# Two graph layers: gated message passing, then attention-weighted neighbour averaging

A Trainium2 kernel in raw Bass, and a series of changes to it. Each change is traced through the code, then its result is given.

The kernel runs in blocks, each giving the engines it uses their own instruction streams, with the ordering between engines written by hand through semaphores. In the two edge phases SP loads index chunks into `idx`, Pool gathers source rows into `got`, the vector engine builds one-hot matrices from `dl`, and the tensor engine multiplies the two (in the second phase after the scalar engine has weighted the one-hots) into `sum_ps`, which is added into a window of `sums`. Edges come in groups `g` of `GROUP` columns; each group runs a number of bodies read at run time, counted across groups by `k`, and each body subtracts `P` from `dl` to move to the next window of destinations. Between the edge phases a gated update, a normalisation and a projection run over `NQ` quads of four 112-node tiles. A last phase forms the means, normalises again and stores the result.

## The inputs

The reference program's inputs, by name, type and shape:

~~~text
x: float32 [6250, 128]
src: int32 [206250]
dst: int32 [206250]
edge_type_9: int32 [206250]
L0_gnn_W_msg: float32 [128, 128]
L0_gnn_b_msg: float32 [128]
L0_gnn_edge_embed: float32 [9, 128]
L0_gnn_W_ih: float32 [384, 128]
L0_gnn_W_hh: float32 [384, 128]
L0_gnn_b_ih: float32 [384]
L0_gnn_b_hh: float32 [384]
L1_gnn_fc_weight: float32 [128, 128]
L1_gnn_attn: float32 [1, 1, 128]
L1_gnn_eps: float32 [1]
~~~

## The kernel

This version passes the check below. Parts that the changes do not touch are left out, as marked.

~~~python
from contextlib import ExitStack, contextmanager
import concourse.bass as bass
from concourse import mybir
F32 = mybir.dt.float32
BF16 = mybir.dt.bfloat16
I32 = mybir.dt.int32
ALU = mybir.AluOpType
ACT = mybir.ActivationFunctionType
AX = mybir.AxisListType
RMAX = bass.bass_isa.ReduceOp.max
P = 128
CHUNK = 7
NC = 4
GROUP = CHUNK * NC
NODES = 112
QUAD = 4
LN_EPS = 1e-5
LEAK = 0.2
FAR = 1.0e6
def graph_layers(nc, x, src, dst, edge_type, W_msg, b_msg, edge_embed, W_ih, W_hh, b_ih, b_hh,
                 fc_weight, attn, eps, out):
    N, D = x.shape
    E = src.shape[0]
    NT = edge_embed.shape[0]
    assert D == P and W_ih.shape == (3 * D, D)
    NG = -(-E // (P * GROUP))
    TILES = NG * GROUP
    QN = QUAD * NODES
    NQ = 2 * (-(-N // (2 * QN)))
    NTL = NQ * QUAD
    NPAD = max(NTL * NODES, N + P)
    MAXB = NG * (-(-N // P))
    WIDE = max(NPAD, NTL * D)
    rows = nc.dram_tensor("rows", [NPAD, 2 * D], F32).ap()
    parts = nc.dram_tensor("parts", [NPAD, 3 * D], BF16).ap()
    with ExitStack() as whole:
        def sb(name, shape, dt, ctx=whole):
            return ctx.enter_context(nc.sbuf_tensor(name, shape, dt))
        def psum(name, shape, dt, ctx):
            return ctx.enter_context(nc.psum_tensor(name, shape, dt))
        def sem(name):
            return whole.enter_context(nc.semaphore(name))
        nodes = sb("nodes", [NODES, NTL, D], F32)
        work = sb("work", [P, WIDE], F32)
        sums = sb("sums", [P, NPAD], F32)
# ... lines 46 to 60 left out
        a_all = sb("a_all", [P, D], F32)
        c_x = sb("c_x", [NODES, 1], F32)
        ones = sb("ones", [NT, 1], F32)
        rdeg = sb("rdeg", [NODES, NTL], F32)
        stats = sb("stats", [NODES, QUAD, 6], F32)
        moments = sb("moments", [NODES, NTL, 2], F32)
        rstd = sb("rstd", [NODES, NTL], F32)
        dl = sb("dl", [P, GROUP], F32)
        idx = sb("idx", [P, NC, CHUNK], I32)
        chunk_begun = sem("chunk_begun")
        @contextmanager
        def every_body(eng, counter):
            eng.reg_mov(counter, 0)
            with eng.Fori(0, NG) as g:
                nw = eng.value_load(nwin_i[0:1, bass.ds(g, 1)], min_val=1, max_val=-(-N // P))
                with eng.Fori(0, nw) as j:
                    yield g, j, eng.snap(counter, min_val=0, max_val=MAXB)
                    eng.reg_add(counter, counter, 1)
        with ExitStack() as ph:
            dst_i = sb("dst_i", [P, TILES], I32, ph)
# ... lines 81 to 112 left out
            with nc.Block() as block:
                @block.sync
                def _(sp):
# ... lines 116 to 130 left out
                    if ft:
                        sp.dma_start(nodes[:, 0:ft, :], x[0:ft * NODES, :].rearrange("(t p) f -> p t f", p=NODES)
                                     ).then_inc(nodes_in, 16)
                    if fr:
                        sp.dma_start(nodes[0:fr, ft, :], x[ft * NODES:N, :]).then_inc(nodes_in, 16)
                    sp.wait_ge(zeros_done, 2)
                    for r in range(NTL * NODES, NPAD, P):
                        m = min(P, NPAD - r)
                        sp.dma_start(rows[r:r + m, :], work[0:m, 0:2 * D]).then_inc(pad_rows_out, 16)
                        sp.dma_start(parts[r:r + m, :], work[0:m, 0:3 * D // 2].bitcast(BF16)
                                     ).then_inc(pad_rows_out, 16)
                    if NPAD > NTL * NODES:
                        sp.wait_ge(pad_rows_out, 32 * (-(-(NPAD - NTL * NODES) // P)))
                    sp.wait_ge(edges_in, 16 * n_edge_dmas)
                    sp.wait_ge(nodes_in, 16 * n_node_dmas)
                @block.gpsimd
                def _(pool):
                    pool.iota(iota_i[:], pattern=[[1, P]], base=0, channel_multiplier=0).then_inc(iota_done, 1)
                    pool.memset(ident[:], 0.0).then_inc(zeroed, 1)
                    pool.wait_ge(zeroed, 1)
                    pool.affine_select(out=ident[:], in_=ident[:], compare_op=ALU.not_equal, fill=1.0, base=0,
                                       pattern=[[-1, P]], channel_multiplier=1).then_inc(select_done, 1)
                    pool.wait_ge(ext_done, 4)
                    pool.partition_all_reduce(ext_all[:], ext[:], P, RMAX).then_inc(ext_reduced, 1)
                @block.scalar
                def _(act):
                    act.dma_start(raw[:, 0, :], W_msg).then_inc(weights_in, 16)
                    act.dma_start(raw[:, 1, :], fc_weight).then_inc(weights_in, 16)
                    act.dma_start(raw[:, 2:5, :], W_ih.rearrange("(g h) k -> h g k", g=3)).then_inc(weights_in, 16)
                    act.dma_start(raw[:, 5:8, :], W_hh.rearrange("(g h) k -> h g k", g=3)).then_inc(weights_in, 16)
                    with nc.allow_non_contiguous_dma(reason="bias columns, 768 elements"):
                        act.dma_start(bih[:], b_ih.rearrange("(g h) -> h g", g=3)).then_inc(small_in, 16)
                        act.dma_start(bhh[:], b_hh.rearrange("(g h) -> h g", g=3)).then_inc(small_in, 16)
                    act.dma_start(table[:], edge_embed).then_inc(small_in, 16)
                    act.dma_start(bmsg[:], b_msg.rearrange("(o f) -> o f", o=1).to_broadcast([NT, D])
                                  ).then_inc(small_in, 16)
                    act.dma_start(a_all[:], attn.rearrange("a b f -> (a b) f").to_broadcast([P, D])
                                  ).then_inc(small_in, 16)
                    act.dma_start(c_x[:], eps.rearrange("(o f) -> o f", o=1).to_broadcast([NODES, 1])
                                  ).then_inc(small_in, 16)
                    act.wait_ge(w_turned, 8)
                    act.copy(wT[:, 0:4, :], w_ps[:, 0:4, :]).then_inc(w_copied, 1)
                    act.copy(wT[:, 4:8, :], w_ps[:, 4:8, :]).then_inc(w_copied, 1)
                @block.tensor
                def _(pe):
                    pe.wait_ge(weights_in, 64)
                    pe.wait_ge(select_done, 1)
                    for i in range(8):
                        pe.transpose(w_ps[:, i, :], raw[:, i, :], ident[:]).then_inc(w_turned, 1)
                @block.vector
                def _(dve):
# ... lines 182 to 184 left out
                    dve.memset(type_i[:, last], 0).then_inc(pads_done, 1)
                    dve.memset(nodes[:, ft:NTL, :], 0.0).then_inc(pads_done, 1)
                    dve.memset(work[:, 0:2 * D], 0.0).then_inc(zeros_done, 1)
                    dve.memset(sums[:], 0.0).then_inc(zeros_done, 1)
# ... lines 189 to 224 left out
        with ExitStack() as ph:
# ... lines 226 to 235 left out
            added = sem("added0")
            dl_done = sem("dl_done0")
            xt_done = sem("xt_done")
            xt_copied = sem("xt_copied")
            with nc.Block() as block:
                @block.sync
                def _(sp):
                    with every_body(sp, sp.alloc_register("k_sp0")) as (g, j, k):
                        for c in range(NC):
                            sp.wait_ge(summed, NC * k + c + 1)
                            sp.dma_start(idx[:, c, :], src_tab[:, bass.ds(g * GROUP + c * CHUNK, CHUNK)]
                                         ).then_inc(idx_in[c], 16)
                @block.gpsimd
                def _(pool):
                    with every_body(pool, pool.alloc_register("k_pool0")) as (g, j, k):
                        for c in range(NC):
                            pool.wait_ge(idx_in[c], 16 * k + 16)
                            pool.sem_inc(chunk_begun, 1)
                            for i in range(CHUNK):
                                pool.indirect_dma_start(
                                    got[:, c, i, :], None, x,
                                    bass.IndirectOffsetOnAxis(ap=idx[:, c, i:i + 1], axis=0)
                                ).then_inc(gathered[c], 16)
                @block.vector
                def _(dve):
                    dve.sem_inc(dl_done, 1)
                    count = dve.alloc_register("k_dve0")
                    dve.reg_mov(count, 0)
                    dve.sem_inc(added, 2)
                    where = dve.alloc_register("where_dve0")
                    with dve.Fori(0, NG) as g:
                        nw = dve.value_load(nwin_i[0:1, bass.ds(g, 1)], min_val=1, max_val=-(-N // P))
                        base = dve.value_load(first_i[0:1, bass.ds(g, 1)], min_val=0, max_val=N - 1)
                        dve.reg_mov(where, base)
                        dve.wait_ge(dl_done, dve.snap(count, min_val=0, max_val=MAXB) + g + 1)
                        dve.tensor_scalar(dl[:], dst_f[:, bass.ds(g * GROUP, GROUP)],
                                          first_f[:, bass.ds(g, 1)], None, ALU.subtract).then_inc(dl_done, 1)
                        with dve.Fori(0, nw) as j:
                            k = dve.snap(count, min_val=0, max_val=MAXB)
                            dve.wait_ge(dl_done, k + g + 2)
                            for c in range(NC):
                                dve.wait_ge(summed, NC * k + c + 1)
                                dve.tensor_tensor(
                                    kind[:, c, :, :],
                                    type_f[:, bass.ds(g * GROUP + c * CHUNK, CHUNK)].unsqueeze(2)
                                    .to_broadcast([P, CHUNK, NT]),
                                    iota_f[:, 0:NT].unsqueeze(1).to_broadcast([P, CHUNK, NT]), ALU.is_equal)
                                dve.tensor_tensor(
                                    hot[:, c, :, :],
                                    iota_f[:].unsqueeze(1).to_broadcast([P, CHUNK, P]),
                                    dl[:, c * CHUNK:(c + 1) * CHUNK].unsqueeze(2).to_broadcast([P, CHUNK, P]),
                                    ALU.is_equal).then_inc(hot_done, 1)
                            dve.wait_ge(hot_done, NC * k + NC)
                            dve.tensor_scalar(dl[:], dl[:], float(P), None, ALU.subtract).then_inc(dl_done, 1)
                            dve.wait_ge(summed, NC * k + 2 * NC)
                            dve.wait_ge(added, 2 * k + 2)
                            at = dve.snap(where, min_val=0, max_val=N - 1)
                            dve.tensor_tensor(sums[:, bass.ds(at, P)], sums[:, bass.ds(at, P)],
                                              sum_ps[:, 0:P], ALU.add).then_inc(added, 1)
                            dve.tensor_tensor(counts[:, bass.ds(at, P)], counts[:, bass.ds(at, P)],
                                              cnt_ps[0:NT, 0:P], ALU.add).then_inc(added, 1)
                            dve.reg_add(where, where, P)
                            dve.reg_add(count, count, 1)
                @block.scalar
                def _(act):
                    act.sem_inc(xt_copied, 1)
                    with act.Fori(0, NQ) as q:
                        act.wait_ge(xt_done, q + 1)
                        act.copy(work[:, bass.ds(q * QN, QN)], xt_ps[:, 0:QN]).then_inc(xt_copied, 1)
                @block.tensor
                def _(pe):
                    for q in range(NQ):
                        pe.wait_ge(xt_copied, q + 1)
                        for i in range(QUAD):
                            t = pe.transpose(xt_ps[:, i * NODES:(i + 1) * NODES],
                                             nodes[:, q * QUAD + i, :],
                                             ident[0:NODES, 0:NODES])
                        t.then_inc(xt_done, 1)
                    pe.sem_inc(summed, NC)
                    with every_body(pe, pe.alloc_register("k_pe0")) as (g, j, k):
                        pe.wait_ge(added, 2 * k + 2)
                        for c in range(NC):
                            pe.wait_ge(gathered[c], 16 * CHUNK * k + 16 * CHUNK)
                            pe.wait_ge(hot_done, NC * k + c + 1)
                            for i in range(CHUNK):
                                n = c * CHUNK + i
                                pe.matmul(cnt_ps[0:NT, 0:P], kind[:, c, i, :], hot[:, c, i, :],
                                          start=(n == 0), stop=(n == GROUP - 1))
                                mm = pe.matmul(sum_ps[:, 0:P], got[:, c, i, :], hot[:, c, i, :],
                                               start=(n == 0), stop=(n == GROUP - 1))
                            mm.then_inc(summed, 1)
        with ExitStack() as ph:
# ... lines 328 to 346 left out
            with nc.Block() as block:
                @block.tensor
                def _(pe):
                    pe.sem_inc(gates, 3)
                    with pe.Fori(0, NQ) as q:
                        cols = bass.ds(q * QN, QN)
                        pe.wait_ge(msg_copied, q + 1)
                        pe.matmul(msg_ps[:, 0:QN], wT[:, 0, :], sums[:, cols], start=True, stop=False)
                        pe.matmul(msg_ps[:, 0:QN], table[:], counts[:, cols], start=False, stop=True
                                  ).then_inc(msg_done, 1)
                        pe.wait_ge(z_done, q + 1)
                        pe.wait_ge(pre_done, 2 * q + 2)
                        pe.matmul(r_ps[:, 0:QN], wT[:, 5, :], work[:, cols], start=True, stop=False)
                        pe.matmul(z_ps[:, 0:QN], wT[:, 6, :], work[:, cols], start=True, stop=False)
                        pe.matmul(h_ps[:, 0:QN], wT[:, 7, :], work[:, cols], start=True, stop=True)
                        pe.wait_ge(msg_copied, q + 2)
                        pe.matmul(r_ps[:, 0:QN], wT[:, 2, :], msg[:], start=False, stop=True).then_inc(gates, 1)
                        pe.matmul(i_ps[:, 0:QN], wT[:, 4, :], msg[:], start=True, stop=True).then_inc(gates, 1)
                        pe.matmul(z_ps[:, 0:QN], wT[:, 3, :], msg[:], start=False, stop=True).then_inc(gates, 1)
                @block.scalar
                def _(act):
                    act.sem_inc(msg_copied, 1)
                    act.sem_inc(z_done, 1)
                    with act.Fori(0, NQ) as q:
                        act.wait_ge(msg_done, q + 1)
                        act.wait_ge(gates, 3 * q + 3)
                        act.copy(msg[:], msg_ps[:, 0:QN]).then_inc(msg_copied, 1)
                        act.wait_ge(gates, 3 * q + 4)
                        act.activation(r_s[:], r_ps[:, 0:QN], ACT.Sigmoid, bias=brz[:, 0:1]).then_inc(r_done, 1)
                        act.wait_ge(gates, 3 * q + 6)
                        act.wait_ge(y_done, 4 * q + 4)
                        act.activation(z_s[:], z_ps[:, 0:QN], ACT.Sigmoid, bias=brz[:, 1:2]).then_inc(z_done, 1)
                        act.wait_ge(pre_done, 2 * q + 4)
                        act.activation(n_s[:], t_s[:], ACT.Tanh, bias=bih[:, 2:3]).then_inc(n_done, 1)
                @block.vector
                def _(dve):
                    dve.sem_inc(pre_done, 2)
                    dve.sem_inc(y_done, 4)
                    with dve.Fori(0, NQ) as q:
                        cols = bass.ds(q * QN, QN)
                        dve.wait_ge(r_done, q + 1)
                        dve.wait_ge(gates, 3 * q + 5)
                        dve.scalar_tensor_tensor(out=t_s[:], in0=h_ps[:, 0:QN], scalar=bhh[:, 2:3], in1=r_s[:],
                                                 op0=ALU.add, op1=ALU.mult).then_inc(pre_done, 1)
                        dve.wait_ge(pre_done, 2 * q + 3)
                        dve.tensor_tensor(t_s[:], t_s[:], i_ps[:, 0:QN], ALU.add).then_inc(pre_done, 1)
                        dve.wait_ge(n_done, q + 1)
                        dve.wait_ge(z_done, q + 2)
                        dve.tensor_tensor(d_s[:], work[:, cols], n_s[:], ALU.subtract).then_inc(y_done, 1)
                        dve.wait_ge(y_done, 4 * q + 5)
                        dve.tensor_tensor(d_s[:], d_s[:], z_s[:], ALU.mult).then_inc(y_done, 1)
                        dve.wait_ge(y_done, 4 * q + 6)
                        dve.tensor_tensor(d_s[:], d_s[:], n_s[:], ALU.add).then_inc(y_done, 1)
                        dve.wait_ge(y_done, 4 * q + 7)
                        dve.tensor_tensor(work[:, cols], work[:, cols], d_s[:], ALU.add).then_inc(y_done, 1)
        with ExitStack() as ph:
# ... lines 403 to 405 left out
            y_copied = sem("y_copied")
            stats_done = sem("stats_done")
            aggr_done = sem("aggr_done")
            spread = sem("spread0")
            with nc.Block() as block:
                @block.tensor
                def _(pe):
                    for q in range(NQ):
                        pe.wait_ge(y_copied, q + 1)
                        for i in range(QUAD):
                            tile = q * QUAD + i
                            pe.matmul(deg_ps[:, tile:tile + 1], counts[:, tile * NODES:(tile + 1) * NODES],
                                      ones[:], start=True, stop=True)
                            t = pe.transpose(y_ps[:, i, :], work[:, tile * NODES:(tile + 1) * NODES], ident[:])
                        t.then_inc(y_turned, 1)
                @block.scalar
                def _(act):
                    act.sem_inc(y_copied, 1)
                    with act.Fori(0, NQ) as q:
                        act.wait_ge(y_turned, q + 1)
                        act.copy(nodes[:, bass.ds(q * QUAD, QUAD), :], y_ps[:]).then_inc(y_copied, 1)
                    act.wait_ge(spread, 1)
                    act.activation(rstd[:], rstd[:], ACT.Sqrt).then_inc(spread, 1)
                @block.vector
                def _(dve):
                    for q in range(NQ):
                        dve.wait_ge(y_copied, q + 2)
                        if q:
                            dve.wait_ge(aggr_done, QUAD * q)
                        for i in range(QUAD):
                            dve.bn_stats(stats[:, i, :], nodes[:, q * QUAD + i, :]).then_inc(stats_done, 1)
                        for i in range(QUAD):
                            dve.wait_ge(stats_done, QUAD * q + i + 1)
                            dve.bn_aggr(moments[:, q * QUAD + i, :], stats[:, i, :]).then_inc(aggr_done, 1)
                    dve.wait_ge(aggr_done, NTL)
                    dve.tensor_scalar(rstd[:], moments[:, :, 1], LN_EPS, None, ALU.add).then_inc(spread, 1)
                    dve.tensor_scalar(rdeg[:], deg_ps[:, 0:NTL], 1.0, None, ALU.max).then_inc(stats_done, 1)
                    dve.wait_ge(stats_done, NTL + 1)
                    dve.reciprocal(rdeg[:], rdeg[:])
                    dve.wait_ge(spread, 2)
                    dve.reciprocal(rstd[:], rstd[:])
        proj = work[0:NODES, 0:NTL * D].rearrange("p (t f) -> p t f", f=D)
        with ExitStack() as ph:
            f_s = sb("f_s", [P, 2, QN], F32, ph)
            rest = sb("rest", [NODES, 2, QUAD, D], F32, ph)
            split = sb("split", [NODES, 2, QUAD, 3, D], BF16, ph)
            f_ps = psum("f_ps", [P, 2, 512], F32, ph)
# ... lines 453 to 461 left out
            parts_out = [sem(f"parts_out{b}") for b in range(2)]
            rows_q = rows[0:NTL * NODES, :].rearrange("(t p) f -> p t f", p=NODES)
            parts_q = parts[0:NTL * NODES, :].rearrange("(t p) (s f) -> p t s f", p=NODES, s=3)
            with nc.Block() as block:
                @block.vector
                def _(dve):
                    with dve.Fori(0, NQ) as q:
                        for i in range(QUAD):
                            t = bass.ds(q * QUAD + i, 1)
                            dve.tensor_scalar(nodes[:, t, :].squeeze(1), nodes[:, t, :].squeeze(1),
                                              moments[:, t, 0], rstd[:, t], ALU.subtract, ALU.mult
                                              ).then_inc(normed, 1)
                    with dve.Fori(0, NQ // 2) as h:
                        for b in range(2):
                            q = h * 2 + b
                            pr = proj[:, bass.ds(q * QUAD, QUAD), :]
                            dve.wait_ge(p_copied, q + 3)
                            dve.wait_ge(parts_out[b], 16 * h + 16)
                            dve.tensor_copy(split[:, b, :, 0, :], pr).then_inc(cut, 1)
                            dve.wait_ge(cut, 4 * q + 1)
                            dve.tensor_tensor(rest[:, b, :, :], pr, split[:, b, :, 0, :], ALU.subtract
                                              ).then_inc(cut, 1)
                            dve.wait_ge(cut, 4 * q + 2)
                            dve.tensor_copy(split[:, b, :, 1, :], rest[:, b, :, :]).then_inc(cut, 1)
                            dve.wait_ge(cut, 4 * q + 3)
                            dve.tensor_tensor(split[:, b, :, 2, :], rest[:, b, :, :], split[:, b, :, 1, :],
                                              ALU.subtract).then_inc(cut, 1)
                @block.tensor
                def _(pe):
                    pe.sem_inc(p_done, 2)
                    for h in range(NQ // 2):
                        for b in range(2):
                            q = h * 2 + b
                            pe.wait_ge(normed, QUAD * q + QUAD)
                            pe.wait_ge(f_copied, q + 1)
                            for i in range(QUAD):
                                t = pe.transpose(f_ps[:, b, i * NODES:(i + 1) * NODES],
                                                 nodes[:, q * QUAD + i, :],
                                                 ident[0:NODES, 0:NODES])
                            t.then_inc(f_turned, 1)
                            pe.wait_ge(f_copied, q + 3)
                            pe.wait_ge(p_copied, q + 1)
                            for i in range(QUAD):
                                mm = pe.matmul(p_ps[:, b, i, :], f_s[:, b, i * NODES:(i + 1) * NODES], wT[:, 1, :],
                                               start=True, stop=True)
                            mm.then_inc(p_done, 1)
                @block.scalar
                def _(act):
                    act.sem_inc(f_copied, 2)
                    act.sem_inc(p_copied, 2)
                    with act.Fori(0, NQ // 2) as h:
                        for b in range(2):
                            q = h * 2 + b
                            act.wait_ge(f_turned, q + 1)
                            act.wait_ge(p_done, q + 1)
                            act.copy(f_s[:, b, :], f_ps[:, b, 0:QN]).then_inc(f_copied, 1)
                            act.wait_ge(p_done, q + 3)
                            act.copy(proj[:, bass.ds(q * QUAD, QUAD), :], p_ps[:, b, :, :]).then_inc(p_copied, 1)
                @block.sync
                def _(sp):
                    for b in range(2):
                        sp.sem_inc(parts_out[b], 16)
                    with sp.Fori(0, NQ // 2) as h:
                        for b in range(2):
                            q = h * 2 + b
                            t = bass.ds(q * QUAD, QUAD)
                            sp.wait_ge(normed, QUAD * q + QUAD)
                            sp.dma_start(rows_q[:, t, D:2 * D], nodes[:, t, :]).then_inc(feat_out, 16)
                            sp.wait_ge(p_copied, q + 3)
                            sp.dma_start(rows_q[:, t, 0:D], proj[:, t, :]).then_inc(proj_out, 16)
                            sp.wait_ge(cut, 4 * q + 4)
                            sp.dma_start(parts_q[:, t, :, :], split[:, b, :, :, :]).then_inc(parts_out[b], 16)
                    sp.wait_ge(feat_out, 16 * NQ)
                    sp.wait_ge(proj_out, 16 * NQ)
                    for b in range(2):
                        sp.wait_ge(parts_out[b], 16 * (NQ // 2) + 16)
        with ExitStack() as ph:
            got = sb("got1", [P, NC, CHUNK, 2 * D], F32, ph)
# ... lines 540 to 558 left out
            win_copied = sem("win_copied")
            dl_done = sem("dl_done1")
            hot_done = sem("hot_done1")
            turned = sem("turned")
# ... lines 563 to 575 left out
            with nc.Block() as block:
                @block.sync
                def _(sp):
                    count = sp.alloc_register("k_sp1")
                    sp.reg_mov(count, 0)
                    where = sp.alloc_register("where_sp1")
                    with sp.Fori(0, NG) as g:
                        nw = sp.value_load(nwin_i[0:1, bass.ds(g, 1)], min_val=1, max_val=-(-N // P))
                        base = sp.value_load(first_i[0:1, bass.ds(g, 1)], min_val=0, max_val=N - 1)
                        sp.reg_mov(where, base)
                        with sp.Fori(0, nw) as j:
                            k = sp.snap(count, min_val=0, max_val=MAXB)
                            at = sp.snap(where, min_val=0, max_val=N - 1)
                            sp.wait_ge(win_copied, k + 1)
                            sp.dma_start(win_in[:].rearrange("p s f -> p (s f)"), parts[bass.ds(at, P), :]
                                         ).then_inc(win_loaded, 16)
                            for c in range(NC):
                                sp.wait_ge(summed, NC * k + c + 1)
                                sp.dma_start(idx[:, c, :], src_tab[:, bass.ds(g * GROUP + c * CHUNK, CHUNK)]
                                             ).then_inc(idx_in[c], 16)
                            sp.reg_add(where, where, P)
                            sp.reg_add(count, count, 1)
                @block.gpsimd
                def _(pool):
                    with every_body(pool, pool.alloc_register("k_pool1")) as (g, j, k):
                        for c in range(NC):
                            pool.wait_ge(idx_in[c], 16 * k + 16)
                            pool.sem_inc(chunk_begun, 1)
                            for i in range(CHUNK):
                                pool.indirect_dma_start(
                                    got[:, c, i, :], None, rows,
                                    bass.IndirectOffsetOnAxis(ap=idx[:, c, i:i + 1], axis=0)
                                ).then_inc(gathered[c], 16)
                @block.vector
                def _(dve):
                    def one_hot(c, k):
                        dve.wait_ge(whot_done, NC * k + c + 1)
                        dve.tensor_tensor(
                            hot[:, c, :, :],
                            iota_f[:].unsqueeze(1).to_broadcast([P, CHUNK, P]),
                            dl[:, c * CHUNK:(c + 1) * CHUNK].unsqueeze(2).to_broadcast([P, CHUNK, P]),
                            ALU.is_equal).then_inc(hot_done, 1)
                    def add_body(at, k):
                        dve.wait_ge(summed, NC * k + NC)
                        dve.tensor_tensor(sums[:, bass.ds(at, P)], sums[:, bass.ds(at, P)],
                                          sum_ps[:, 0:P], ALU.add).then_inc(added, 1)
                    dve.memset(sums[:], 0.0).then_inc(bank_zero, 1)
                    dve.memset(sum_ps[:, 0:P], 0.0).then_inc(bank_zero, 1)
                    dve.wait_ge(bank_zero, 2)
                    dve.sem_inc(q_done, 2)
                    dve.sem_inc(dl_done, 1)
                    count = dve.alloc_register("k_dve1")
                    dve.reg_mov(count, 0)
                    where = dve.alloc_register("where_dve1")
                    before = dve.alloc_register("before_dve1")
                    dve.reg_mov(before, 0)
                    with dve.Fori(0, NG) as g:
                        nw = dve.value_load(nwin_i[0:1, bass.ds(g, 1)], min_val=1, max_val=-(-N // P))
                        base = dve.value_load(first_i[0:1, bass.ds(g, 1)], min_val=0, max_val=N - 1)
                        dve.reg_mov(where, base)
                        dve.wait_ge(dl_done, dve.snap(count, min_val=0, max_val=MAXB) + g + 1)
                        dve.tensor_scalar(dl[:], dst_f[:, bass.ds(g * GROUP, GROUP)],
                                          first_f[:, bass.ds(g, 1)], None, ALU.subtract).then_inc(dl_done, 1)
                        with dve.Fori(0, nw) as j:
                            k = dve.snap(count, min_val=0, max_val=MAXB)
                            dve.wait_ge(dl_done, k + g + 2)
                            one_hot(0, k)
                            one_hot(1, k)
                            for c in range(NC):
                                n = NC * k + c
                                el = got[:, c, :, 0:D]
                                er = er_ps[:, c % 2, 0:CHUNK * D].rearrange("p (i f) -> p i f", f=D)
                                dve.wait_ge(gathered[c], 16 * CHUNK * k + 16 * CHUNK)
                                dve.wait_ge(er_done, n + NC + 1)
                                dve.tensor_tensor(s_s[:], el, er, ALU.add).then_inc(s_done, 1)
# ... lines 651 to 663 left out
                                mm.then_inc(e_done, 1)
                                if c == 0:
                                    add_body(dve.snap(before, min_val=0, max_val=N - 1), k)
                                dve.wait_ge(gate_done, n + 1)
                                dve.wait_ge(e_done, n + 1)
                                dve.tensor_tensor(eg_s[:, c, :], e_s[:, c, :], gate_s[:, c, :], ALU.mult
                                                  ).then_inc(eg_done, 1)
                            dve.wait_ge(hot_done, NC * k + NC)
                            dve.tensor_scalar(dl[:], dl[:], float(P), None, ALU.subtract).then_inc(dl_done, 1)
                            dve.reg_add(count, count, 1)
                            dve.reg_mov(before, dve.snap(where, min_val=0, max_val=N - 1))
                            dve.reg_add(where, where, P)
                    add_body(dve.snap(before, min_val=0, max_val=N - 1), dve.snap(count, min_val=0, max_val=MAXB))
                @block.scalar
                def _(act):
                    def copy_hot(c, k):
                        n = NC * k + c
                        act.wait_ge(turned, n + 1)
                        act.wait_ge(er_done, n + NC - 1)
                        act.copy(hot_t[:, c % 2, :, :],
                                 hot_ps[:, c % 2, 0:CHUNK * P].rearrange("p (i e) -> p i e", e=P)
                                 ).then_inc(hot_copied, 1)
                    act.sem_inc(win_copied, 1)
                    act.sem_inc(hot_copied, 2)
                    act.sem_inc(whot_done, NC)
                    with every_body(act, act.alloc_register("k_act1")) as (g, j, k):
                        act.wait_ge(win_loaded, 16 * k + 16)
                        act.wait_ge(er_done, NC * k + NC)
                        act.copy(win[:], win_in[:]).then_inc(win_copied, 1)
                        copy_hot(0, k)
                        for c in range(NC):
                            n = NC * k + c
                            if c + 1 < NC:
                                copy_hot(c + 1, k)
                            act.wait_ge(q_done, n + 3)
                            act.activation(gate_s[:, c, :], q_s[:, c, :], ACT.Sigmoid).then_inc(gate_done, 1)
                            act.wait_ge(eg_done, n + 1)
                            act.activation(w_s[:, c, :], eg_s[:, c, :], ACT.Sigmoid).then_inc(w_done, 1)
                            act.wait_ge(w_done, n + 1)
                            act.wait_ge(summed, n + NC - 1)
                            for i in range(CHUNK):
                                m = act.activation(whot[:, c % 2, i, :], hot[:, c, i, :], ACT.Copy,
                                                   scale=w_s[:, c, i:i + 1])
                            m.then_inc(whot_done, 1)
                @block.tensor
                def _(pe):
                    def turn(c, k):
                        n = NC * k + c
                        pe.wait_ge(hot_done, n + 1)
                        pe.wait_ge(hot_copied, n + 1)
                        for i in range(CHUNK):
                            t = pe.transpose(hot_ps[:, c % 2, i * P:(i + 1) * P], hot[:, c, i, :], ident_b[:])
                        t.then_inc(turned, 1)
                    def sum_chunk(c, k):
                        n = NC * k + c
                        if c == 0:
                            pe.wait_ge(added, k + 1)
                        pe.wait_ge(whot_done, n + NC + 1)
                        pe.wait_ge(gathered[c], 16 * CHUNK * k + 16 * CHUNK)
                        for i in range(CHUNK):
                            mm = pe.matmul(sum_ps[:, 0:P], got[:, c, i, D:2 * D], whot[:, c % 2, i, :],
                                           start=(c == 0 and i == 0), stop=(c == NC - 1 and i == CHUNK - 1))
                        mm.then_inc(summed, 1)
                    pe.sem_inc(er_done, NC)
                    pe.sem_inc(summed, NC)
                    with every_body(pe, pe.alloc_register("k_pe1")) as (g, j, k):
                        turn(0, k)
                        pe.wait_ge(win_copied, k + 2)
# ... lines 732 to 745 left out
        with ExitStack() as ph:
            mean_s = sb("mean_s", [NODES, QUAD, D], F32, ph)
            m_ps = psum("m_ps", [NODES, QUAD, D], F32, ph)
            m_turned = sem("m_turned")
            steps = sem("steps")
            spread = sem("spread1")
            finished = sem("finished")
            stored = sem("stored")
            S = 2 + 2 * QUAD
            with nc.Block() as block:
                @block.tensor
                def _(pe):
                    for q in range(NQ):
                        pe.wait_ge(steps, S * q + 1)
                        for i in range(QUAD):
                            tile = q * QUAD + i
                            t = pe.transpose(m_ps[:, i, :], sums[:, tile * NODES:(tile + 1) * NODES], ident[:])
                        t.then_inc(m_turned, 1)
                @block.scalar
                def _(act):
                    act.wait_ge(spread, 1)
                    act.activation(rstd[:], rstd[:], ACT.Sqrt).then_inc(spread, 1)
                @block.vector
                def _(dve):
                    dve.sem_inc(steps, 1)
                    for q in range(NQ):
                        t = slice(q * QUAD, (q + 1) * QUAD)
                        dve.wait_ge(m_turned, q + 1)
                        dve.wait_ge(steps, S * q + 1)
                        dve.tensor_tensor(mean_s[:], m_ps[:],
                                          rdeg[:, t].unsqueeze(2).to_broadcast([NODES, QUAD, D]), ALU.mult
                                          ).then_inc(steps, 1)
                        dve.wait_ge(steps, S * q + 2)
                        dve.scalar_tensor_tensor(out=nodes[:, t, :], in0=nodes[:, t, :], scalar=c_x[:],
                                                 in1=mean_s[:], op0=ALU.mult, op1=ALU.add).then_inc(steps, 1)
                        dve.wait_ge(steps, S * q + 3)
                        for i in range(QUAD):
                            dve.bn_stats(stats[:, i, :], nodes[:, q * QUAD + i, :]).then_inc(steps, 1)
                        for i in range(QUAD):
                            dve.wait_ge(steps, S * q + 4 + i)
                            dve.bn_aggr(moments[:, q * QUAD + i, :], stats[:, i, :]).then_inc(steps, 1)
                    dve.wait_ge(steps, S * NQ + 1)
                    dve.tensor_scalar(rstd[:], moments[:, :, 1], LN_EPS, None, ALU.add).then_inc(spread, 1)
                    dve.wait_ge(spread, 2)
                    dve.reciprocal(rstd[:], rstd[:]).then_inc(spread, 1)
                    dve.wait_ge(spread, 3)
                    with dve.Fori(0, NTL) as t:
                        one = bass.ds(t, 1)
                        dve.tensor_scalar(nodes[:, one, :].squeeze(1), nodes[:, one, :].squeeze(1),
                                          moments[:, one, 0], rstd[:, one], ALU.subtract, ALU.mult
                                          ).then_inc(finished, 1)
                @block.sync
                def _(sp):
                    at, n = 0, 0
                    while at < ft:
                        m = min(2 * QUAD, ft - at)
                        sp.wait_ge(finished, at + m)
                        sp.dma_start(out[at * NODES:(at + m) * NODES, :].rearrange("(t p) f -> p t f", p=NODES),
                                     nodes[:, at:at + m, :]).then_inc(stored, 16)
                        at, n = at + m, n + 1
                    if fr:
                        sp.wait_ge(finished, ft + 1)
                        sp.dma_start(out[ft * NODES:N, :], nodes[0:fr, ft, :]).then_inc(stored, 16)
                        n += 1
                    sp.wait_ge(stored, 16 * n)
_INS = ['x', 'src', 'dst', 'edge_type_9', 'L0_gnn_W_msg', 'L0_gnn_b_msg', 'L0_gnn_edge_embed', 'L0_gnn_W_ih',
        'L0_gnn_W_hh', 'L0_gnn_b_ih', 'L0_gnn_b_hh', 'L1_gnn_fc_weight', 'L1_gnn_attn', 'L1_gnn_eps']
def kernel(**inputs):
# ... lines 814 to 819 left out
    for name in _INS:
        a = _np.ascontiguousarray(inputs[name])
        arrays[f"in_{name}_dram"] = a
        args.append(nc.dram_tensor(f"in_{name}_dram", a.shape, _mybir.dt.from_np(a.dtype), kind="ExternalInput").ap())
    out = nc.dram_tensor("out_0_dram", inputs['x'].shape, _mybir.dt.float32, kind="ExternalOutput").ap()
# ... lines 825 to 828 left out
~~~

## The check

Each version is built for the chip and then run in the instruction-level simulator with its race detector on. The run must end, and the outputs must be finite and agree with the reference within bounds. A version can fail by a data race (a PSUM bank conflict among them), a semaphore race, a deadlock, NaN or inf, wrong values, a read of memory that it has not written, or a refusal by the build. The simulator fills memory that was never written with NaN and refuses most reads of bytes that still belong to an earlier tile.

## Change 1, to the kernel above

~~~diff
--- before.py
+++ after.py
@@ -67,7 +67,6 @@
         rstd = sb("rstd", [NODES, NTL], F32)
         dl = sb("dl", [P, GROUP], F32)
         idx = sb("idx", [P, NC, CHUNK], I32)
-        chunk_begun = sem("chunk_begun")
         @contextmanager
         def every_body(eng, counter):
             eng.reg_mov(counter, 0)
@@ -250,7 +249,6 @@
                     with every_body(pool, pool.alloc_register("k_pool0")) as (g, j, k):
                         for c in range(NC):
                             pool.wait_ge(idx_in[c], 16 * k + 16)
-                            pool.sem_inc(chunk_begun, 1)
                             for i in range(CHUNK):
                                 pool.indirect_dma_start(
                                     got[:, c, i, :], None, x,
@@ -258,7 +256,6 @@
                                 ).then_inc(gathered[c], 16)
                 @block.vector
                 def _(dve):
-                    dve.sem_inc(dl_done, 1)
                     count = dve.alloc_register("k_dve0")
                     dve.reg_mov(count, 0)
                     dve.sem_inc(added, 2)
@@ -267,12 +264,12 @@
                         nw = dve.value_load(nwin_i[0:1, bass.ds(g, 1)], min_val=1, max_val=-(-N // P))
                         base = dve.value_load(first_i[0:1, bass.ds(g, 1)], min_val=0, max_val=N - 1)
                         dve.reg_mov(where, base)
-                        dve.wait_ge(dl_done, dve.snap(count, min_val=0, max_val=MAXB) + g + 1)
+                        k0 = dve.snap(count, min_val=0, max_val=MAXB)
                         dve.tensor_scalar(dl[:], dst_f[:, bass.ds(g * GROUP, GROUP)],
                                           first_f[:, bass.ds(g, 1)], None, ALU.subtract).then_inc(dl_done, 1)
+                        dve.wait_ge(dl_done, k0 + g + 1)
                         with dve.Fori(0, nw) as j:
                             k = dve.snap(count, min_val=0, max_val=MAXB)
-                            dve.wait_ge(dl_done, k + g + 2)
                             for c in range(NC):
                                 dve.wait_ge(summed, NC * k + c + 1)
                                 dve.tensor_tensor(
@@ -287,6 +284,7 @@
                                     ALU.is_equal).then_inc(hot_done, 1)
                             dve.wait_ge(hot_done, NC * k + NC)
                             dve.tensor_scalar(dl[:], dl[:], float(P), None, ALU.subtract).then_inc(dl_done, 1)
+                            dve.wait_ge(dl_done, k + g + 2)
                             dve.wait_ge(summed, NC * k + 2 * NC)
                             dve.wait_ge(added, 2 * k + 2)
                             at = dve.snap(where, min_val=0, max_val=N - 1)
@@ -600,7 +598,6 @@
                     with every_body(pool, pool.alloc_register("k_pool1")) as (g, j, k):
                         for c in range(NC):
                             pool.wait_ge(idx_in[c], 16 * k + 16)
-                            pool.sem_inc(chunk_begun, 1)
                             for i in range(CHUNK):
                                 pool.indirect_dma_start(
                                     got[:, c, i, :], None, rows,
@@ -623,7 +620,6 @@
                     dve.memset(sum_ps[:, 0:P], 0.0).then_inc(bank_zero, 1)
                     dve.wait_ge(bank_zero, 2)
                     dve.sem_inc(q_done, 2)
-                    dve.sem_inc(dl_done, 1)
                     count = dve.alloc_register("k_dve1")
                     dve.reg_mov(count, 0)
                     where = dve.alloc_register("where_dve1")
@@ -633,12 +629,12 @@
                         nw = dve.value_load(nwin_i[0:1, bass.ds(g, 1)], min_val=1, max_val=-(-N // P))
                         base = dve.value_load(first_i[0:1, bass.ds(g, 1)], min_val=0, max_val=N - 1)
                         dve.reg_mov(where, base)
-                        dve.wait_ge(dl_done, dve.snap(count, min_val=0, max_val=MAXB) + g + 1)
+                        k0 = dve.snap(count, min_val=0, max_val=MAXB)
                         dve.tensor_scalar(dl[:], dst_f[:, bass.ds(g * GROUP, GROUP)],
                                           first_f[:, bass.ds(g, 1)], None, ALU.subtract).then_inc(dl_done, 1)
+                        dve.wait_ge(dl_done, k0 + g + 1)
                         with dve.Fori(0, nw) as j:
                             k = dve.snap(count, min_val=0, max_val=MAXB)
-                            dve.wait_ge(dl_done, k + g + 2)
                             one_hot(0, k)
                             one_hot(1, k)
                             for c in range(NC):
@@ -670,9 +666,10 @@
                                                   ).then_inc(eg_done, 1)
                             dve.wait_ge(hot_done, NC * k + NC)
                             dve.tensor_scalar(dl[:], dl[:], float(P), None, ALU.subtract).then_inc(dl_done, 1)
-                            dve.reg_add(count, count, 1)
+                            dve.wait_ge(dl_done, k + g + 2)
                             dve.reg_mov(before, dve.snap(where, min_val=0, max_val=N - 1))
                             dve.reg_add(where, where, P)
+                            dve.reg_add(count, count, 1)
                     add_body(dve.snap(before, min_val=0, max_val=N - 1), dve.snap(count, min_val=0, max_val=MAXB))
                 @block.scalar
                 def _(act):
@@ -768,8 +765,8 @@
                 @block.vector
                 def _(dve):
                     dve.sem_inc(steps, 1)
-                    for q in range(NQ):
-                        t = slice(q * QUAD, (q + 1) * QUAD)
+                    with dve.Fori(0, NQ) as q:
+                        t = bass.ds(q * QUAD, QUAD)
                         dve.wait_ge(m_turned, q + 1)
                         dve.wait_ge(steps, S * q + 1)
                         dve.tensor_tensor(mean_s[:], m_ps[:],
@@ -780,10 +777,12 @@
                                                  in1=mean_s[:], op0=ALU.mult, op1=ALU.add).then_inc(steps, 1)
                         dve.wait_ge(steps, S * q + 3)
                         for i in range(QUAD):
-                            dve.bn_stats(stats[:, i, :], nodes[:, q * QUAD + i, :]).then_inc(steps, 1)
+                            dve.bn_stats(stats[:, i, :], nodes[:, bass.ds(q * QUAD + i, 1), :].squeeze(1)
+                                         ).then_inc(steps, 1)
                         for i in range(QUAD):
                             dve.wait_ge(steps, S * q + 4 + i)
-                            dve.bn_aggr(moments[:, q * QUAD + i, :], stats[:, i, :]).then_inc(steps, 1)
+                            dve.bn_aggr(moments[:, bass.ds(q * QUAD + i, 1), :].squeeze(1), stats[:, i, :]
+                                        ).then_inc(steps, 1)
                     dve.wait_ge(steps, S * NQ + 1)
                     dve.tensor_scalar(rstd[:], moments[:, :, 1], LN_EPS, None, ALU.add).then_inc(spread, 1)
                     dve.wait_ge(spread, 2)
~~~

The change deletes `chunk_begun`, moves the `dl_done` waits from ahead of the next uses of `dl` to just after its writes without the initial increment, and makes the last phase's vector loop a `Fori`. Two things are to be checked: whether each `indirect_dma_start` still starts only after its `idx_in[c]` wait is met, and whether every `dl_done` threshold equals the number of `dl` writes issued by then.

In both edge phases `pool.wait_ge(idx_in[c], 16 * k + 16)` now stands directly ahead of the seven gathers that read `idx[:, c, i:i + 1]`. SP adds 16 per load of `idx[:, c, :]`, so the threshold counts every load through body `k`. The Trainium skill, "DMA: Bandwidth & Descriptors", states that the issuing sequencer makes a semaphore wait before dispatch. The deleted `pool.sem_inc(chunk_begun, 1)` held nothing back, so the gathers stay behind the wait.

Each group writes `dl` once with `tensor_scalar`, and each body subtracts once. After a group's first write the count is `k0 + g + 1`; after body `k` it is `k + g + 2`. With two bodies in group 0 the counts are 1, 2, 3, and group 1's first write makes 4 = 2 + 1 + 1. Every wait needs the newest write and precedes the next use of `dl`, while `dve.wait_ge(hot_done, NC * k + NC)` keeps the subtract behind the readers.

In the last phase each `Fori` pass adds 1 + 1 + 4 + 4 = 10 = `S` to `steps`, above the initial 1, so its thresholds hold too.

Verdict: it passes the check.

Result: the version passed the check.

## Change 2, on top of change 1

~~~diff
--- before.py
+++ after.py
@@ -426,19 +426,21 @@
                     act.activation(rstd[:], rstd[:], ACT.Sqrt).then_inc(spread, 1)
                 @block.vector
                 def _(dve):
-                    for q in range(NQ):
+                    dve.sem_inc(stats_done, QUAD)
+                    dve.sem_inc(aggr_done, QUAD)
+                    with dve.Fori(0, NQ) as q:
                         dve.wait_ge(y_copied, q + 2)
-                        if q:
-                            dve.wait_ge(aggr_done, QUAD * q)
+                        dve.wait_ge(aggr_done, QUAD * q + QUAD)
                         for i in range(QUAD):
-                            dve.bn_stats(stats[:, i, :], nodes[:, q * QUAD + i, :]).then_inc(stats_done, 1)
+                            dve.bn_stats(stats[:, i, :], nodes[:, bass.ds(q * QUAD + i, 1), :].squeeze(1)).then_inc(stats_done, 1)
                         for i in range(QUAD):
-                            dve.wait_ge(stats_done, QUAD * q + i + 1)
-                            dve.bn_aggr(moments[:, q * QUAD + i, :], stats[:, i, :]).then_inc(aggr_done, 1)
-                    dve.wait_ge(aggr_done, NTL)
+                            dve.wait_ge(stats_done, QUAD * q + QUAD + i + 1)
+                            dve.bn_aggr(moments[:, bass.ds(q * QUAD + i, 1), :].squeeze(1), stats[:, i, :]
+                                        ).then_inc(aggr_done, 1)
+                    dve.wait_ge(aggr_done, NTL + QUAD)
                     dve.tensor_scalar(rstd[:], moments[:, :, 1], LN_EPS, None, ALU.add).then_inc(spread, 1)
                     dve.tensor_scalar(rdeg[:], deg_ps[:, 0:NTL], 1.0, None, ALU.max).then_inc(stats_done, 1)
-                    dve.wait_ge(stats_done, NTL + 1)
+                    dve.wait_ge(stats_done, NTL + QUAD + 1)
                     dve.reciprocal(rdeg[:], rdeg[:])
                     dve.wait_ge(spread, 2)
                     dve.reciprocal(rstd[:], rstd[:])
~~~

The change turns the vector loop over `stats` and `moments` into a `Fori`, starts `stats_done` and `aggr_done` at `QUAD`, and raises their thresholds by `QUAD`. Two things are to be checked: whether each raised threshold, after the loop too, is met only when the `stats`, `moments` or `rdeg` writes it guards are complete, and whether the register-indexed slices of `nodes` and `moments` address the same tiles.

`aggr_done` starts at 4 and gains 4 per pass, so `QUAD * q + QUAD` is reached only when every `bn_aggr` of earlier passes has finished reading `stats`; pass 0 asks for 4 and finds 4. `stats_done` also starts at 4. Tile `i` of pass `q` brings it to 4q + 4 + i + 1, exactly the threshold ahead of that tile's `bn_aggr`. After the loop `NTL + QUAD` counts all `NTL` aggregations above the initial 4, so `moments` is complete before `rstd` is formed. The write of `rdeg` raises `stats_done` to `NTL + QUAD + 1`, the value awaited before `dve.reciprocal(rdeg[:], rdeg[:])`. That wait is needed, since the Trainium skill, "VectorE: DVE Perf Modes", says program order alone does not make a same-engine read after a write safe.

`bass.ds(q * QUAD + i, 1)` selects one tile, and `.squeeze(1)` drops that axis of length 1. `nodes` then gives `[NODES, D]` and `moments` gives `[NODES, 2]` at tile 4q + i, as the plain index did. `dve.wait_ge(y_copied, q + 2)`, one initial increment plus q + 1 copies, still orders the reads of `nodes` behind ACT.

Verdict: it passes the check.

Result: the version passed the check.

## Change 3, to the kernel above

~~~diff
--- before.py
+++ after.py
@@ -258,7 +258,6 @@
                                 ).then_inc(gathered[c], 16)
                 @block.vector
                 def _(dve):
-                    dve.sem_inc(dl_done, 1)
                     count = dve.alloc_register("k_dve0")
                     dve.reg_mov(count, 0)
                     dve.sem_inc(added, 2)
~~~

The change removes the vector engine's initial increment of `dl_done0` in the first edge phase and keeps every wait on `dl_done` there unchanged. Two things are to be checked: whether the wait before the first `tensor_scalar` into `dl` has an earlier increment that satisfies it, and whether the wait for `k + g + 2` is met once the writes of `dl` that `hot` depends on are complete.

Before the first `tensor_scalar` into `dl` the vector engine executes `dve.wait_ge(dl_done, dve.snap(count, min_val=0, max_val=MAXB) + g + 1)`. With `count` at 0 and `g` at 0 it asks for 1. The increment ahead of it is gone, so `dl_done` is 0. The next increment hangs on that `tensor_scalar`, behind the wait on the same engine, so the vector engine waits for its own later instruction.

The inner wait for `k + g + 2` asks for 2 in body 0. By then only the group's first write would have counted, giving 1; the second count comes from the subtract at the end of that body. This is a second fault, and it lies later in program order, so the first wait stops the engine before it.

The others stop behind the vector engine. `dve.sem_inc(added, 2)` has let PE into body 0, but PE cannot multiply chunk 0 without `hot_done` at 1, and the vector engine would raise that inside the body it never enters. `summed` therefore stays at 4 from `pe.sem_inc(summed, NC)`. SP in body 1 needs 5 before reloading chunk 0, and Pool needs that reload. No engine can release another: the phase deadlocks.

Verdict: it deadlocks.

Result: the version deadlocked.

~~~text
DeadlockException: Deadlock detected!
simulate(): machine quiescent with 40 timeline(s) still parked — deadlock:
  Core 0: DVE waits for an instruction of its own.
  The program has branches, so an instruction said to be still to come may never run.
  Core 0: DVE is stuck at I-2931 (FusedRegOps, just before kernel.py:270): dl_done0 (Sem127) is 0 and must be >= 1. DVE 
~~~

## Change 4, to the kernel above

~~~diff
--- before.py
+++ after.py
@@ -247,10 +247,12 @@
                                          ).then_inc(idx_in[c], 16)
                 @block.gpsimd
                 def _(pool):
+                    chunks = pool.alloc_register("chunks0")
+                    pool.reg_mov(chunks, 0)
                     with every_body(pool, pool.alloc_register("k_pool0")) as (g, j, k):
                         for c in range(NC):
                             pool.wait_ge(idx_in[c], 16 * k + 16)
-                            pool.sem_inc(chunk_begun, 1)
+                            pool.reg_add(chunks, chunks, 1)
                             for i in range(CHUNK):
                                 pool.indirect_dma_start(
                                     got[:, c, i, :], None, x,
@@ -258,7 +260,6 @@
                                 ).then_inc(gathered[c], 16)
                 @block.vector
                 def _(dve):
-                    dve.sem_inc(dl_done, 1)
                     count = dve.alloc_register("k_dve0")
                     dve.reg_mov(count, 0)
                     dve.sem_inc(added, 2)
@@ -267,12 +268,12 @@
                         nw = dve.value_load(nwin_i[0:1, bass.ds(g, 1)], min_val=1, max_val=-(-N // P))
                         base = dve.value_load(first_i[0:1, bass.ds(g, 1)], min_val=0, max_val=N - 1)
                         dve.reg_mov(where, base)
-                        dve.wait_ge(dl_done, dve.snap(count, min_val=0, max_val=MAXB) + g + 1)
+                        k0 = dve.snap(count, min_val=0, max_val=MAXB)
                         dve.tensor_scalar(dl[:], dst_f[:, bass.ds(g * GROUP, GROUP)],
                                           first_f[:, bass.ds(g, 1)], None, ALU.subtract).then_inc(dl_done, 1)
+                        dve.wait_ge(dl_done, k0 + g + 1)
                         with dve.Fori(0, nw) as j:
                             k = dve.snap(count, min_val=0, max_val=MAXB)
-                            dve.wait_ge(dl_done, k + g + 2)
                             for c in range(NC):
                                 dve.wait_ge(summed, NC * k + c + 1)
                                 dve.tensor_tensor(
@@ -287,6 +288,7 @@
                                     ALU.is_equal).then_inc(hot_done, 1)
                             dve.wait_ge(hot_done, NC * k + NC)
                             dve.tensor_scalar(dl[:], dl[:], float(P), None, ALU.subtract).then_inc(dl_done, 1)
+                            dve.wait_ge(dl_done, k + g + 2)
                             dve.wait_ge(summed, NC * k + 2 * NC)
                             dve.wait_ge(added, 2 * k + 2)
                             at = dve.snap(where, min_val=0, max_val=N - 1)
@@ -597,10 +599,12 @@
                             sp.reg_add(count, count, 1)
                 @block.gpsimd
                 def _(pool):
+                    chunks = pool.alloc_register("chunks1")
+                    pool.reg_mov(chunks, 0)
                     with every_body(pool, pool.alloc_register("k_pool1")) as (g, j, k):
                         for c in range(NC):
                             pool.wait_ge(idx_in[c], 16 * k + 16)
-                            pool.sem_inc(chunk_begun, 1)
+                            pool.reg_add(chunks, chunks, 1)
                             for i in range(CHUNK):
                                 pool.indirect_dma_start(
                                     got[:, c, i, :], None, rows,
@@ -623,7 +627,6 @@
                     dve.memset(sum_ps[:, 0:P], 0.0).then_inc(bank_zero, 1)
                     dve.wait_ge(bank_zero, 2)
                     dve.sem_inc(q_done, 2)
-                    dve.sem_inc(dl_done, 1)
                     count = dve.alloc_register("k_dve1")
                     dve.reg_mov(count, 0)
                     where = dve.alloc_register("where_dve1")
@@ -633,12 +636,12 @@
                         nw = dve.value_load(nwin_i[0:1, bass.ds(g, 1)], min_val=1, max_val=-(-N // P))
                         base = dve.value_load(first_i[0:1, bass.ds(g, 1)], min_val=0, max_val=N - 1)
                         dve.reg_mov(where, base)
-                        dve.wait_ge(dl_done, dve.snap(count, min_val=0, max_val=MAXB) + g + 1)
+                        k0 = dve.snap(count, min_val=0, max_val=MAXB)
                         dve.tensor_scalar(dl[:], dst_f[:, bass.ds(g * GROUP, GROUP)],
                                           first_f[:, bass.ds(g, 1)], None, ALU.subtract).then_inc(dl_done, 1)
+                        dve.wait_ge(dl_done, k0 + g + 1)
                         with dve.Fori(0, nw) as j:
                             k = dve.snap(count, min_val=0, max_val=MAXB)
-                            dve.wait_ge(dl_done, k + g + 2)
                             one_hot(0, k)
                             one_hot(1, k)
                             for c in range(NC):
@@ -670,6 +673,7 @@
                                                   ).then_inc(eg_done, 1)
                             dve.wait_ge(hot_done, NC * k + NC)
                             dve.tensor_scalar(dl[:], dl[:], float(P), None, ALU.subtract).then_inc(dl_done, 1)
+                            dve.wait_ge(dl_done, k + g + 2)
                             dve.reg_add(count, count, 1)
                             dve.reg_mov(before, dve.snap(where, min_val=0, max_val=N - 1))
                             dve.reg_add(where, where, P)
~~~

The change replaces both `chunk_begun` increments with additions to a Pool register, and moves the `dl_done` waits to just after the writes of `dl`, without the initial increments. Two things are to be checked: whether the `dl_done` thresholds count exactly the writes of `dl` up to each wait, and whether the gathers into `got` stay ordered behind `idx_in[c]` with `reg_add` in between.

Group `g` writes `dl` once with `tensor_scalar` and each body subtracts once, each write adding 1 to a `dl_done` that now starts at 0. After the group's first write the count is `k0 + g + 1`, with `k0` snapped just before; after body `k` it is `k + g + 2`. In numbers: 1 and 2 for group 0 with one body, then 3 for group 1, where `k0 + g + 1` is 1 + 1 + 1. Every threshold equals the full count, so no wait passes while its newest write is pending. The outer wait precedes the first body's one-hots; the inner wait precedes the next body and the next group's overwrite. `dve.wait_ge(hot_done, NC * k + NC)` keeps the subtract behind the readers of `dl`.

On Pool, `pool.reg_add(chunks, chunks, 1)` stands between `pool.wait_ge(idx_in[c], 16 * k + 16)` and the seven gathers. `chunks` is a separate register, set to 0 before the loops, so the counter behind `k` and the thresholds 16, 32 and so on are untouched. The wait belongs to Pool's own sequencer and comes before dispatch, so each gather still follows the complete load of `idx[:, c, :]`.

Verdict: it passes the check.

Result: the version passed the check.
